# A change to a kernel

A Trainium2 kernel in raw Bass for eight cores. Each change is traced through the code before it is run; then its result is given, and at the end why.

## The kernel

This version passes the check below. Parts that the changes do not touch are left out, as marked.

~~~python
from contextlib import ExitStack
import numpy as np
import ml_dtypes
import concourse.bass as bass
import concourse.mybir as mybir
from concourse.bass_utils import run_bass_kernel_spmd
F32 = mybir.dt.float32
BF16 = mybir.dt.bfloat16
AX = mybir.AxisListType.X
AF = mybir.ActivationFunctionType
ALU = mybir.AluOpType
NT = 64
NQ = 32
KR = 4
NS = KR * NQ
LAST = (KR - 1) * NQ
EPS = 1e-5
ISQ = 1.0 / 32.0
NXN = 12
FOLD_AT = {2: 1, 3: 3, 4: 3, 5: 3, 6: 3, 7: 3}
def folds_before(g):
    return sum(n for k, n in FOLD_AT.items() if k < g)
def chunk_piece(q):
    a, b = q * 10 // 16, (q + 1) * 10 // 16
    return a if b > a and a < 16 else None
class Arena:
    def __init__(self, nc, at):
        self.nc, self.at = nc, at
    def new(self, name, shape, dt):
        size = int(np.prod(shape[1:])) * (2 if dt == BF16 else 4)
        t = self.nc.alloc_sbuf_tensor_at(name, shape, dt, offset=self.at)
        self.at += (size + 31) // 32 * 32
        return t
def landed(e, sems, i):
    n = len(sems)
    e.wait_ge(sems[i % n], 16 * (i // n + 1))
def out_rows(h):
    return np.concatenate([np.arange(128 * i + 64 * h, 128 * i + 64 * h + 64) for i in range(NT)])
def build():
    nc = bass.Bass("TRN2", target_bir_lowering=False)
    def dram_in(n, s, dt=F32):
        return nc.dram_tensor(n, s, dt, kind="ExternalInput").ap()
    def scratch(n, s, dt=F32):
        return nc.dram_tensor(n, s, dt, kind="Internal").ap()
    x_d = dram_in("x", [8192, 1024])
    wp0_d, wdT_d, wcN_d, wcT_d, wrT_d, wT_d, wq_d, wk_d, wvT_d = (
        dram_in(n, [1024, 1024]) for n in ("wp0", "wdT", "wcN", "wcT", "wrT", "wT", "wq", "wk", "wvT"))
    ldT_d = dram_in("ldT", [100, 4])
    da_d = dram_in("da", [100, 1024])
    luT_d = dram_in("luT", [4, 50])
    uaT_d = dram_in("uaT", [50, 1024])
    rows_d = dram_in("rows", [5, 1024])
    cf_d = dram_in("cf", [128, 280])
    cb_d = dram_in("cb", [128, 264], BF16)
    sc_xn3 = scratch("sc_xn3", [NT, 128, 1024], BF16)
    sc_x2 = scratch("sc_x2", [NQ, 128, 1024])
    sc_qT = scratch("sc_qT", [NQ, 128, 1024], BF16)
    sc_z = scratch("sc_z", [NQ, 128, 1024])
    out_d = nc.dram_tensor("out", [4096, 1024], F32, kind="ExternalOutput").ap()
    base = Arena(nc, (int(nc.sbuf_base) + 63) // 64 * 64)
    cf = base.new("cf_sb", [128, 280], F32)
    cb = base.new("cb_sb", [128, 264], BF16)
    s_eps = base.new("s_eps", [128, 1], F32)
    ident, ones_f = cf[:, 0:128], cf[:, 145:273]
    bqT, bkT, Dcol = cf[:, 128:136], cf[:, 136:144], cf[:, 144:145]
    sel2 = cf[0:2, 273:275]
    L_b, ones_b = cb[:, 0:128], cb[:, 131:259]
    half0, half1 = cb[:, 129:131], cb[:, 128:130]
    mv1 = base.new("mv1", [128, NT, 2], F32)
    r1 = base.new("r1", [128, NT], F32)
    nm1 = base.new("nm1", [128, NT], F32)
    bst = [base.new(f"bst{p}", [128, 12], F32) for p in range(4)]
    rp = base.new("rp", [128, 8, 2], F32)
    rsum = base.new("rsum", [128, 8], F32)
    s_row = base.new("s_row", [2, 512], F32)
    scol = base.new("scol", [128, 8], F32)
    mv2 = [base.new(f"mv2_{p}", [128, 4], F32) for p in range(2)]
    mv3 = [base.new(f"mv3_{p}", [128, 6], F32) for p in range(2)]
    mv4 = [base.new(f"mv4_{p}", [128, 4], F32) for p in range(2)]
    bqh = base.new("bqh", [128, 8, 2], BF16)
    c_col = base.new("c_col", [128, 8], F32)
    dotb = base.new("dotb", [128, 10], F32)
    kap = base.new("kap", [128, NQ], F32)
    nb = [base.new(f"nb{p}", [128, NQ], F32) for p in range(2)]
    l_run = base.new("l_run", [128, NQ], F32)
    mxs = base.new("mxs", [128, 4, 4], F32)
    al = base.new("al", [128, 4], F32)
    ls = base.new("ls", [128, 4], F32)
    rl = base.new("rl", [128, 4], F32)
    alp = base.new("alp", [128, 4], F32)
    W_eff = base.new("W_eff", [128, 8, 1024], BF16)
    bf_bc = base.new("bf_bc", [128, 1024], F32)
    zone1 = base.at
    z1 = Arena(nc, zone1)
    W_dd = z1.new("W_dd", [128, 8, 1024], BF16)
    WrT = z1.new("WrT", [128, 8, 1024], BF16)
    xr = [z1.new(f"xr{p}", [128, 1024], F32) for p in range(6)]
    A1_bc = z1.new("A1_bc", [128, 1024], F32)
    bd_bc = z1.new("bd_bc", [128, 1024], F32)
    zone2 = z1.at
    z2 = Arena(nc, zone2)
    R2 = z2.new("R2", [128, 1024], F32)
    BC = z2.new("BC", [128, 1024], F32)
    pass_at = z2.at
    p1 = Arena(nc, pass_at)
    Wp0 = p1.new("Wp0", [128, 8, 1024], BF16)
    WdT = p1.new("WdT", [128, 8, 1024], BF16)
    stage_at = p1.at
    stg = [p1.new(f"stg{p}", [128, 1024], F32) for p in range(2)]
    prod = nc.alloc_sbuf_tensor_at("prod", [128, 3712], F32, offset=stage_at)
    p1.at = stage_at + 3712 * 4
    xn_at = p1.at
    xn1 = [p1.new(f"xn1_{p}", [128, 1024], BF16) for p in range(NXN)]
    diag = nc.alloc_sbuf_tensor_at("diag", [128, 8, 128], F32, offset=xn_at)
    junk1 = nc.alloc_sbuf_tensor_at("junk1", [128, 512], F32, offset=xn_at + 4096)
    s_hi = nc.alloc_sbuf_tensor_at("s_hi", [128, 8, 128], BF16, offset=xn_at + 4 * 2048)
    s_lo = nc.alloc_sbuf_tensor_at("s_lo", [128, 8, 128], BF16, offset=xn_at + 5 * 2048)
    racc = p1.new("racc", [128, 3, 512], F32)
    wc_at = p1.at
    WcN = p1.new("WcN", [128, 8, 1024], BF16)
    WcT = p1.new("WcT", [128, 8, 1024], BF16)
    lo = Arena(nc, wc_at + 16384)
    ldT = lo.new("ldT_sb", [100, 4], BF16)
    luT = lo.new("luT_sb", [4, 50], BF16)
    da_sb = lo.new("da_sb", [100, 1024], BF16)
    uaT = lo.new("uaT_sb", [50, 1024], BF16)
    t1 = lo.new("t1", [4, 1024], BF16)
    t2 = lo.new("t2", [50, 1024], BF16)
    over1 = p1.at
    p2 = Arena(nc, pass_at)
    xnb = p2.new("xnb", [128, 1024], BF16)
    xnT = [p2.new(f"xnT{p}", [128, 8, 128], BF16) for p in range(5)]
    D_ = [p2.new(f"dl{p}", [128, 1024], F32) for p in range(2)]
    p2_at, p2.at = p2.at, stage_at
    E_ = [p2.new(f"ea{p}", [128, 1024], F32) for p in range(2)]
    u1b = p2.new("u1b", [128, 1024], F32)
    g_ = [p2.new(f"g{p}", [128, 1024], BF16) for p in range(2)]
    x1 = [p2.new(f"x1_{p}", [128, 1024], F32) for p in range(2)]
    x1b = [p2.new(f"x1b{p}", [128, 1024], F32) for p in range(2)]
    x2 = [p2.new(f"x2_{p}", [128, 1024], F32) for p in range(2)]
    xn3b = [p2.new(f"xn3b{p}", [128, 1024], BF16) for p in range(2)]
    assert p2.at <= wc_at, (p2.at, wc_at)
    p2b = Arena(nc, p2_at)
    xn2b = p2b.new("xn2b", [128, 1024], BF16)
    xn2T = [p2b.new(f"xn2T{p}", [128, 8, 128], BF16) for p in range(2)]
    sq3 = p2b.new("sq3", [128, 1024], BF16)
    Cs = p2b.new("Cs", [128, 1024], F32)
    assert p2b.at <= stage_at
    p2c = Arena(nc, wc_at)
    Wq = p2c.new("Wq", [128, 8, 1024], BF16)
    Wk = p2c.new("Wk", [128, 8, 1024], BF16)
    M = nc.alloc_sbuf_tensor_at("M", [128, 8, 1024], BF16, offset=zone1)
    qa = Arena(nc, zone1 + 16384)
    xqT = [qa.new(f"xqT{p}", [128, 8, 512], BF16) for p in range(2)]
    qo = [qa.new(f"qo{p}", [128, 4, 8, 128], BF16) for p in range(2)]
    bkB = qa.new("bkB", [128, 8, 128], BF16)
    c2b = qa.new("c2b", [128, 1024], F32)
    ch = [Arena(nc, zone2), Arena(nc, zone1)]
    KT = [ch[p].new(f"KT{p}", [128, 8, 2048], BF16) for p in range(2)]
    V = [ch[p].new(f"V{p}", [128, 16, 1024], BF16) for p in range(2)]
    assert ch[1].at <= zone2
    at = Arena(nc, ch[0].at)
    assert ch[0].at <= wc_at + 32768
    qT = [at.new(f"qT{p}", [128, 8, 128], BF16) for p in range(3)]
    P = [at.new(f"P{p}", [128, 2048], BF16) for p in range(2)]
    PT = [at.new(f"PT{p}", [128, 16, 128], BF16) for p in range(2)]
    bv_bc = at.new("bv_bc", [128, 1024], F32)
    zs = [at.new(f"zs{p}", [128, 1024], F32) for p in range(2)]
    zl = [at.new(f"zl{p}", [128, 1024], F32) for p in range(2)]
    xg = [nc.alloc_sbuf_tensor_at(f"xg{p}", [128, 4, 1024], BF16, offset=at.at - 16384 + p * 8192)
          for p in range(2)]
    junk2 = at.new("junk2", [128, 1024], BF16)
    lr = Arena(nc, zone2)
    WvT = lr.new("WvT", [128, 8, 1024], BF16)
    x2l = [lr.new(f"x2l{p}", [128, 1024], F32) for p in range(2)]
    x3 = [lr.new(f"x3_{p}", [128, 1024], F32) for p in range(2)]
    x3f = [lr.new(f"x3f{p}", [128, 1024], F32) for p in range(2)]
    ot = [lr.new(f"ot{p}", [128, 1024], F32) for p in range(2)]
    zn = [lr.new(f"zn{p}", [128, 1024], BF16) for p in range(2)]
    znT = [lr.new(f"znT{p}", [128, 8, 128], BF16) for p in range(2)]
    xn4 = [lr.new(f"xn4_{p}", [128, 1024], BF16) for p in range(2)]
    xn4T = [lr.new(f"xn4T{p}", [128, 8, 128], BF16) for p in range(2)]
    assert lr.at <= ch[0].at
    END = max(at.at, over1, p2c.at)
    assert END <= 229368, (END, at.at, over1, p2c.at)
    def banks(*named):
        with ExitStack() as st:
            return [st.enter_context(nc.psum_tensor(n, [128, 512 * k], F32)) for n, k in named]
    G0, G1, G2, Srow, G3, G4, G5, rot = banks(("G0", 1), ("G1", 1), ("G2", 1), ("Srow", 1), ("G3", 1),
                                              ("G4", 1), ("G5", 1), ("rot", 1))
    PF, Cc, PZ, PY = banks(("PF", 2), ("Cc", 2), ("PZ", 2), ("PY", 2))
    PCs, PU, LoA, LoB = banks(("PCs", 2), ("PU", 2), ("LoA", 2), ("LoB", 2))
    Pc2, Pc, Ps0, Mq0, Mq1, Mq2, Mq3 = banks(("Pc2", 2), ("Pc", 1), ("Ps0", 1), ("Mq0", 1), ("Mq1", 1),
                                             ("Mq2", 1), ("Mq3", 1))
    Mq = [Mq0, Mq1, Mq2, Mq3]
    PS, PV, EP = banks(("PS", 4), ("PV", 2), ("EP", 2))
    S = nc.alloc_semaphore
    def ring(n, k):
        return [S(f"{n}{p}") for p in range(k)]
    cb_ld, cf_ld, row_ld, eps_v = S("cb_ld"), S("cf_ld"), S("row_ld"), S("eps_v")
    lora_ld, wfold_ld, wc_ld = S("lora_ld"), S("wfold_ld"), S("wc_ld")
    stg_ld = ring("stg_ld", 2)
    stg_p = S("stg_p")
    wqk_ld, wv_ld, bv_ld = S("wqk_ld"), S("wv_ld"), S("bv_ld")
    lora_mm, lora_cp = S("lora_mm"), S("lora_cp")
    x_ld = ring("x_ld", 6)
    bs1_v, mv1_v, r1_s, nm1_v, xn1_s = S("bs1_v"), S("mv1_v"), S("r1_s"), S("nm1_v"), S("xn1_s")
    g02_mm, g35_mm = S("g02_mm"), S("g35_mm")
    ra_mm, rb_mm, rc_mm, ra_v, rb_v, rc_v = (S(n) for n in ("ra_mm", "rb_mm", "rc_mm", "ra_v", "rb_v", "rc_v"))
    f_mm, f_cp, r1a_s = S("f_mm"), S("f_cp"), S("r1a_s")
    srow_cp, scol_mm, scol_v, shl_v = S("srow_cp"), S("scol_mm"), S("scol_v"), S("shl_v")
    row_v, prod_v, rsum_v, diag_v = S("row_v"), S("prod_v"), S("rsum_v"), S("diag_v")
# ... lines 213 to 243 left out
    def product(t, out, lhs, rhs, sem):
        for h in range(2):
            for k in range(8):
                ins = t.matmul(out[:, h * 512:(h + 1) * 512], lhs(k), rhs(k, h), start=(k == 0), stop=(k == 7))
        ins.then_inc(sem, 1)
    def halves(w):
        return lambda k, h: w[:, k, h * 512:(h + 1) * 512]
    def tensor_lora(t):
        t.wait_ge(lora_ld, 64)
        for h in range(2):
            ins = t.matmul(LoA[0:4, h * 512:(h + 1) * 512], ldT[:, :], da_sb[:, h * 512:(h + 1) * 512],
                           start=True, stop=True)
        ins.then_inc(lora_mm, 1)
        t.wait_ge(lora_cp, 1)
        for h in range(2):
            ins = t.matmul(LoB[0:50, h * 512:(h + 1) * 512], luT[:, :], t1[:, h * 512:(h + 1) * 512],
                           start=True, stop=True)
        ins.then_inc(lora_mm, 1)
        t.wait_ge(lora_cp, 2)
    def tensor_lora_block(t, m):
        lo_ps = (LoA, LoB)[m % 2]
        if m >= 2:
            t.wait_ge(lora_cp, 2 + m - 1)
        for h in range(2):
            ins = t.matmul(lo_ps[:, h * 512:(h + 1) * 512], t2[:, m * 128:(m + 1) * 128],
                           uaT[:, h * 512:(h + 1) * 512], start=True, stop=True)
        ins.then_inc(lora_mm, 1)
    def tensor_pass1(t):
# ... lines 272 to 274 left out
        def block(ps, c0, n, i, row, col, first, last):
            xn = xn1[i % NXN]
            return t.matmul(ps[:, c0:c0 + n], xn[:, row * 128:(row + 1) * 128], xn[:, col * 128:col * 128 + n],
                            start=first, stop=last)
        def rows_0_1(i):
            t.wait_ge(xn1_s, i + 1)
            xn = xn1[i % NXN]
            block(G0, 0, 512, i, 0, 0, i == 0, i == NT - 1)
            block(G1, 0, 512, i, 0, 4, i == 0, i == NT - 1)
            block(G2, 0, 512, i, 1, 1, i == 0, i == NT - 1)
            t.matmul(Srow[0:2, :], half0, xn[:, 0:512], start=(i == 0), stop=False)
            return t.matmul(Srow[0:2, :], half1, xn[:, 512:1024], start=False, stop=(i == NT - 1))
        def rows_2_4(i):
            block(G3, 0, 512, i, 2, 2, i == 0, i == NT - 1)
            block(G4, 0, 512, i, 3, 3, i == 0, i == NT - 1)
            return block(G5, 0, 512, i, 4, 4, i == 0, i == NT - 1)
        def rotating(g, parts, sem):
            for row, col, c0, n in parts:
                for i in range(8 * g, 8 * g + 8):
                    ins = block(rot, c0, n, i, row, col, i == 8 * g, i == 8 * g + 7)
            ins.then_inc(sem, 1)
        def fold_half(u):
            m, h = u // 2, u % 2
            if u == 0:
                t.wait_ge(wfold_ld, 64)
            for k in range(8):
                ins = t.matmul(rot[:, :], Wp0[:, k, m * 128:(m + 1) * 128], WdT[:, k, h * 512:(h + 1) * 512],
                               start=(k == 0), stop=(k == 7))
            ins.then_inc(f_mm, 1)
        for g in range(8):
            nf = FOLD_AT.get(g, 0)
# ... lines 306 to 351 left out
    def column_sum(t):
        t.wait_ge(srow_cp, 1)
        t.wait_ge(cf_ld, 16)
        for j in range(4):
            ins = t.matmul(Srow[:, 2 * j:2 * j + 2], s_row[:, j * 128:(j + 1) * 128], sel2, start=True, stop=True)
        ins.then_inc(scol_mm, 1)
    def tensor_sums(t):
        t.wait_ge(shl_v, 2)
        t.wait_ge(row_v, 2)
        t.wait_ge(prod_v, 2)
        for h in range(2):
            for j, s_ in enumerate((s_hi, s_lo)):
                for k in range(8):
                    ins = t.matmul(PCs[:, h * 512:(h + 1) * 512], s_[:, k, :], WcT[:, k, h * 512:(h + 1) * 512],
                                   start=(j == 0 and k == 0), stop=(j == 1 and k == 7))
        ins.then_inc(cs_mm, 1)
    PRODS = []
# ... lines 369 to 374 left out
    def tensor_uc(t):
        started = [False, False]
        t.wait_ge(scol_v, 1)
        for j, (at_, first, n) in enumerate(PRODS):
            t.wait_ge(prod_v, j + 1)
            while n > 0:
                h = first // 512
                m = min(n, 512 * (h + 1) - first)
                t.matmul(PU[:, first:first + m], ones_f, prod[:, at_:at_ + m], start=not started[h], stop=False)
                started[h] = True
                at_, first, n = at_ + m, first + m, n - m
# ... lines 386 to 389 left out
    def tensor_delta(t, i):
        landed(t, xnT_ld, i)
        if i == 0:
            t.wait_ge(prod_v, 5)
            t.wait_ge(row_v, 5)
            t.wait_ge(f_cp, 16)
        else:
            t.wait_ge(zb_v, i)
        product(t, PZ, lambda k: xnT[i % 5][:, k, :], halves(W_dd), z_mm)
    def tensor_total(t, i):
        t.wait_ge(g_v, i + 1)
        if i == 0:
            t.wait_ge(r2_v, 1)
        else:
            t.wait_ge(cs_v, i)
        for h in range(2):
            ins = t.matmul(Cc[:, h * 512:(h + 1) * 512], ones_b, g_[i % 2][:, h * 512:(h + 1) * 512],
                           start=True, stop=True)
        ins.then_inc(c_mm, 1)
    def tensor_y(t, i):
        if i == 0:
            t.wait_ge(stg_p, 8)
            t.wait_ge(rc_v, 8)
            t.wait_ge(prod_v, 6)
# ... lines 414 to 425 left out
    def tensor_ffn(t, i):
        landed(t, xn2T_ld, i)
        if i == 0:
            t.wait_ge(stg_p, 16)
            t.wait_ge(bc_v, 1)
        else:
            t.wait_ge(x2_v, i)
        product(t, PF, lambda k: xn2T[i % 2][:, k, :], halves(W_eff), ff_mm)
# ... lines 434 to 516 left out
                t.wait_ge(z_v, n)
            for j in range(16):
                for h in range(2):
                    ins = t.matmul(PV[:, h * 512:(h + 1) * 512], PT[n % 2][:, j, :],
                                   V[r % 2][:, j, h * 512:(h + 1) * 512], start=(j == 0), stop=(j == 15))
            ins.then_inc(pv_mm, 1)
        def project(q):
            landed(t, znT_ld, q)
            if q == 0:
                t.wait_ge(wv_ld, 128)
            if q >= 2:
                t.wait_ge(ot_v, q - 1)
                t.wait_ge(x3_v, q)
            elif q == 1:
                t.wait_ge(x3_v, 1)
            product(t, EP, lambda k: znT[q % 2][:, k, :], halves(WvT), wv_mm)
        def ffn(q):
            landed(t, xn4T_ld, q)
            t.wait_ge(x3_v, min(q + 2, NQ))
            if q > 0:
                t.wait_ge(ot_v, q)
            product(t, EP, lambda k: xn4T[q % 2][:, k, :], halves(W_eff), f2_mm)
        for n in range(-2, NS + 3):
            if n + 2 < NS:
                scores(n + 2)
            if n - 3 >= LAST:
                ffn(n - 3 - LAST)
            if 0 <= n < NS:
                values(n)
            if LAST <= n - 1 < NS:
                project(n - 1 - LAST)
    def stats(v, src, st, bs_v, done, out, out_v):
        v.bn_stats(st[:, 0:6], src[:, 0:512]).then_inc(bs_v, 1)
        v.bn_stats(st[:, 6:12], src[:, 512:1024]).then_inc(bs_v, 1)
        v.wait_ge(bs_v, done)
        v.bn_aggr(out, st[:, :]).then_inc(out_v, 1)
    def vector_pass1(v):
        v.memset(s_eps[:, :], EPS).then_inc(eps_v, 1)
        v.memset(rp[:, :, :], 0.0).then_inc(eps_v, 1)
        def add_rot(g, j, mm, sem):
            v.wait_ge(mm, g + 1)
            if g == 0:
                v.tensor_copy(racc[:, j, :], rot[:, :]).then_inc(sem, 1)
            else:
                v.wait_ge(sem, g)
                v.tensor_add(racc[:, j, :], racc[:, j, :], rot[:, :]).then_inc(sem, 1)
        for b in range(NT // 2):
            for i in (2 * b, 2 * b + 1):
                landed(v, x_ld, i)
                stats(v, xr[i % 6], bst[i % 4], bs1_v, 2 * i + 2, mv1[:, i, :], mv1_v)
            if b >= 4 and b % 4 == 0:
                add_rot(b // 4 - 1, 0, ra_mm, ra_v)
            if b >= 5 and b % 4 == 1:
                add_rot(b // 4 - 1, 1, rb_mm, rb_v)
            if b >= 6 and b % 4 == 2:
                add_rot(b // 4 - 1, 2, rc_mm, rc_v)
            v.wait_ge(r1_s, 2 * b + 2)
            v.scalar_tensor_tensor(nm1[:, 2 * b:2 * b + 2], mv1[:, 2 * b:2 * b + 2, 0], -1.0, r1[:, 2 * b:2 * b + 2],
                                   ALU.mult, ALU.mult).then_inc(nm1_v, 2)
        def row_part(j, src, a, b, n):
            v.wait_ge(row_v, j)
            v.scalar_tensor_tensor(junk1[:, 0:n], src, 1.0, WcN[:, a, b * 128:b * 128 + n], ALU.mult, ALU.mult,
                                   accum_out=rp[:, a, ROWS_OF[a]:ROWS_OF[a] + 1]).then_inc(row_v, 1)
            ROWS_OF[a] += 1
        def product_part(j, src, a):
            at_, first, n = PRODS[j]
            v.tensor_mul(prod[:, at_:at_ + n], src, WcT[:, a, first:first + n]).then_inc(prod_v, 1)
        ROWS_OF = [0] * 8
        v.wait_ge(wc_ld, 64)
        v.wait_ge(stg_p, 16)
        v.wait_ge(g02_mm, 1)
        v.wait_ge(eps_v, 2)
        add_rot(7, 0, ra_mm, ra_v)
        product_part(0, G0[:, :], 0)
        product_part(1, G1[:, :], 0)
        product_part(2, G2[:, 128:512], 1)
        v.wait_ge(scol_mm, 1)
        v.tensor_copy(scol[:, 0:4], Srow[:, 0:8:2]).then_inc(scol_v, 1)
        v.tensor_copy(scol[:, 4:8], Srow[:, 1:8:2]).then_inc(scol_v, 1)
        v.wait_ge(scol_v, 2)
        v.tensor_copy(s_hi[:, :, :], scol[:, :].to_broadcast([128, 8, 128])).then_inc(shl_v, 1)
        v.wait_ge(shl_v, 1)
        v.tensor_sub(s_lo[:, :, :], scol[:, :].to_broadcast([128, 8, 128]), s_hi[:, :, :]).then_inc(shl_v, 1)
        add_rot(7, 1, rb_mm, rb_v)
        v.wait_ge(g35_mm, 1)
        product_part(3, G3[:, 128:512], 2)
        product_part(4, G4[:, 128:512], 3)
        product_part(5, G5[:, 128:512], 4)
        add_rot(7, 2, rc_mm, rc_v)
        row_part(0, G0[:, 128:512], 0, 1, 384)
        row_part(1, G1[:, :], 0, 4, 512)
        row_part(2, G2[:, :], 1, 1, 512)
        row_part(3, G3[:, :], 2, 2, 512)
        row_part(4, G4[:, :], 3, 3, 512)
        row_part(5, G5[:, :], 4, 4, 512)
        v.wait_ge(ra_v, 8)
        v.wait_ge(rb_v, 8)
        v.wait_ge(rc_v, 8)
        product_part(6, racc[:, 0, 0:384], 1)
        product_part(7, racc[:, 0, 384:512], 3)
        product_part(8, racc[:, 1, 0:256], 2)
        product_part(9, racc[:, 1, 384:512], 6)
        product_part(10, racc[:, 2, 128:384], 5)
        row_part(6, racc[:, 0, 0:384], 1, 5, 384)
        row_part(7, racc[:, 0, 384:512], 3, 7, 128)
        row_part(8, racc[:, 1, 0:256], 2, 6, 256)
        row_part(9, racc[:, 1, 256:512], 6, 6, 256)
        row_part(10, racc[:, 2, 0:384], 5, 5, 384)
        row_part(11, racc[:, 2, 384:512], 7, 7, 128)
        v.wait_ge(row_v, 12)
        v.tensor_add(rsum[:, :], rp[:, :, 0], rp[:, :, 1]).then_inc(rsum_v, 1)
        v.wait_ge(rsum_v, 1)
        for a in range(8):
            v.tensor_scalar_mul(diag[:, a, :], ident, rsum[:, a:a + 1]).then_inc(diag_v, 1)
    def vector_tables(v):
        v.wait_ge(row_ld, 80)
        v.wait_ge(cs_mm, 1)
        v.tensor_mul(BC[:, :], BC[:, :], PCs[:, :]).then_inc(bc_v, 1)
        v.wait_ge(uc_mm, 1)
        v.tensor_mul(R2[:, :], R2[:, :], PU[:, :]).then_inc(r2_v, 1)
    def vector_pass2(v):
        def x2_add(i):
            v.wait_ge(ff_mm, i + 1)
            v.wait_ge(x1b_p, i + 1)
            if i >= 2:
                if i - 2 < NT:
                    landed(v, x2_st, i - 2)
                v.wait_ge(xn3_s, i - 1)
            m = mv3[i % 2]
            v.scalar_tensor_tensor(x2[i % 2][:, :], PF[:, :], 1.0, x1b[i % 2][:, :], ALU.mult, ALU.add,
                                   accum_out=m[:, 0:1]).then_inc(x2_v, 1)
            v.wait_ge(x2_v, i + 1)
            v.scalar_tensor_tensor(m[:, 4:5], m[:, 0:1], -1.0 / 1048576.0, m[:, 0:1], ALU.mult,
                                   ALU.mult).then_inc(m3_v, 1)
            v.wait_ge(m3_v, i + 1)
            v.tensor_scalar_add(m[:, 4:5], m[:, 4:5], EPS).then_inc(e3_v, 1)
        def scaled(i):
            v.wait_ge(dl_s, i + 1)
            if i == 0:
                v.wait_ge(bc_v, 1)
            if i >= 2:
                v.wait_ge(y_mm, i - 1)
                v.wait_ge(c_mm, i - 1)
            v.tensor_mul(g_[i % 2][:, :], D_[i % 2][:, :], BC[:, :]).then_inc(g_v, 1)
        def x1_add(i):
            v.wait_ge(y_mm, i + 1)
            v.wait_ge(u_p, i + 1)
            if i >= 2:
                v.wait_ge(xn2_s, i - 1)
                v.wait_ge(x1b_p, i - 1)
            v.tensor_add(x1[i % 2][:, :], PY[:, :], E_[i % 2][:, :]).then_inc(x1_v, 1)
        def running(i):
            landed(v, x_ld, NT + i)
            if i == 0:
                v.tensor_copy(u1b[:, :], xr[(NT + i) % 6][:, :]).then_inc(u1_v, 1)
            else:
                v.wait_ge(cs_v, i)
                v.wait_ge(u_p, i)
                v.tensor_add(u1b[:, :], Cs[:, :], xr[(NT + i) % 6][:, :]).then_inc(u1_v, 1)
        def carry(i):
            v.wait_ge(c_mm, i + 1)
            if i == 0:
                v.tensor_copy(Cs[:, :], Cc[:, :]).then_inc(cs_v, 1)
            else:
                v.tensor_add(Cs[:, :], Cs[:, :], Cc[:, :]).then_inc(cs_v, 1)
        def shift3(i):
            v.wait_ge(r3b_s, i + 1)
            m = mv3[i % 2]
            v.scalar_tensor_tensor(m[:, 3:4], m[:, 0:1], -1.0 / 1024.0, m[:, 2:3], ALU.mult,
                                   ALU.mult).then_inc(nm3_v, 1)
        def stats2(i):
            v.wait_ge(x1_v, i + 1)
            stats(v, x1[i % 2], bst[2 + i % 2], bs2_v, 2 * i + 2, mv2[i % 2][:, 0:2], mv2_v)
        def delta_in(i):
            v.wait_ge(z_mm, i + 1)
            if i >= 2:
                v.wait_ge(da_p, i - 1)
            v.tensor_add(D_[i % 2][:, :], PZ[:, :], bd_bc[:, :]).then_inc(zb_v, 1)
        def shift2(i):
            v.wait_ge(r2b_s, i + 1)
            m = mv2[i % 2]
            v.scalar_tensor_tensor(m[:, 3:4], m[:, 0:1], -1.0, m[:, 2:3], ALU.mult, ALU.mult).then_inc(nm2_v, 1)
        def prepare_qk():
            v.tensor_copy(bqh[:, :, 0], bqT).then_inc(bq_v, 1)
            v.wait_ge(bq_v, 1)
            v.tensor_sub(bqh[:, :, 1], bqT, bqh[:, :, 0]).then_inc(bq_v, 1)
            v.tensor_mul(dotb[:, 0:8], bqT, bkT).then_inc(dot_v, 1)
            v.wait_ge(dot_v, 1)
            v.reduce_sum(dotb[:, 8:9], dotb[:, 0:8], AX).then_inc(dot_v, 1)
# ... lines 706 to 749 left out
    def vector_attention(v):
        def maxima(m, h):
            v.wait_ge(s_mm, 4 * m + 2 * h + 2)
            v.reduce_max(mxs[:, m % 4, h:h + 1], PS[:, h * 1024:(h + 1) * 1024], AX).then_inc(mx_v, 1)
# ... lines 754 to 769 left out
        def normalizer(m):
            r, q, c = m // NQ, m % NQ, m % 4
            if r == 0:
                return
            v.wait_ge(ex_s, m + 1)
            v.wait_ge(al_s, m - NQ + 1)
# ... lines 776 to 784 left out
        def sums(n):
            r, p = n // NQ, n % 2
            v.wait_ge(pv_mm, n + 1)
            if r == KR - 1:
# ... lines 789 to 792 left out
                v.scalar_tensor_tensor(zn[p][:, :], PV[:, :], rl[:, n % 4:n % 4 + 1], zl[p][:, :], ALU.mult,
                                       ALU.add).then_inc(z_v, 1)
                return
            if n >= 2:
                landed(v, z_st, n - 2)
# ... lines 798 to 803 left out
        def x3_add(q):
            v.wait_ge(wv_mm, q + 1)
            v.wait_ge(x2b_p, q + 1)
            if q >= 2:
                v.wait_ge(xn4_s, q - 1)
                v.wait_ge(x3f_p, q - 1)
            v.tensor_add(x3[q % 2][:, :], EP[:, :], x2l[q % 2][:, :]).then_inc(x3_v, 1)
            v.wait_ge(x3_v, q + 1)
            stats(v, x3[q % 2], bst[q % 2], bs4_v, 2 * q + 2, mv4[q % 2][:, 0:2], mv4_v)
        def shift4(q):
            v.wait_ge(r4b_s, q + 1)
            m = mv4[q % 2]
            v.scalar_tensor_tensor(m[:, 3:4], m[:, 0:1], -1.0, m[:, 2:3], ALU.mult, ALU.mult).then_inc(nm4_v, 1)
        def out_add(q):
            v.wait_ge(f2_mm, q + 1)
            v.wait_ge(x3f_p, q + 1)
            if q >= 2:
                landed(v, o_st, q - 2)
            v.tensor_add(ot[q % 2][:, :], EP[:, :], x3f[q % 2][:, :]).then_inc(ot_v, 1)
# ... lines 823 to 840 left out
    def inv_std(s, src, out, sem_a, sem_b, count, inc):
        s.activation(out, src, AF.Ln, bias=s_eps[:, :]).then_inc(sem_a, inc)
        s.wait_ge(sem_a, count)
        s.activation(out, out, AF.Exp, scale=-0.5).then_inc(sem_b, inc)
    def scalar_pass1(s):
# ... lines 846 to 851 left out
        def lora_block(m):
            s.wait_ge(lora_mm, 3 + m)
            s.copy(W_eff[:, m, :], (LoA, LoB)[m % 2][:, :]).then_inc(lora_cp, 1)
        def fold_copy(u):
            m, h = u // 2, u % 2
            s.wait_ge(f_mm, u + 1)
            s.copy(W_dd[:, m, h * 512:(h + 1) * 512], rot[:, :]).then_inc(f_cp, 1)
        fold = 0
        for b in range(NT // 2 + 4):
            if b < NT // 2:
# ... lines 862 to 864 left out
                for i in (2 * b, 2 * b + 1):
                    if i >= NXN:
                        s.wait_ge(rc_mm, (i - NXN) // 8 + 1)
                    s.activation(xn1[i % NXN][:, :], xr[i % 6][:, :], AF.Identity, bias=nm1[:, i:i + 1],
                                 scale=r1[:, i:i + 1]).then_inc(xn1_s, 1)
            if b < 2:
                for m in range(4 * b, 4 * b + 4):
# ... lines 872 to 885 left out
    def scalar_pass2(s):
        def normal1(i):
            landed(s, x_ld, NT + i)
            if i >= 1:
                landed(s, xnT_ld, i - 1)
            s.activation(xnb[:, :], xr[(NT + i) % 6][:, :], AF.Identity, bias=nm1[:, i:i + 1],
                         scale=r1[:, i:i + 1]).then_inc(xnb_s, 1)
        def softplus(i):
            s.wait_ge(zb_v, i + 1)
            s.activation(D_[i % 2][:, :], D_[i % 2][:, :], AF.Exp).then_inc(e_s, 1)
            s.wait_ge(e_s, i + 1)
            s.activation(D_[i % 2][:, :], D_[i % 2][:, :], AF.Ln, bias=1.0).then_inc(dl_s, 1)
        def decay(i):
            s.wait_ge(da_p, i + 1)
            s.activation(E_[i % 2][:, :], E_[i % 2][:, :], AF.Exp).then_inc(ea_s, 1)
        def normal2(i):
            s.wait_ge(mv2_v, i + 1)
            m = mv2[i % 2]
            inv_std(s, m[:, 1:2], m[:, 2:3], r2a_s, r2b_s, i + 1, 1)
            s.wait_ge(nm2_v, i + 1)
            if i >= 1:
                landed(s, xn2T_ld, i - 1)
            s.activation(xn2b[:, :], x1[i % 2][:, :], AF.Identity, bias=m[:, 3:4],
                         scale=m[:, 2:3]).then_inc(xn2_s, 1)
        def rstd3(i):
            m = mv3[i % 2]
            s.wait_ge(x2_v, i + 1)
            if i >= 1:
                s.wait_ge(q3_s, i)
            s.activation(sq3[:, :], x2[i % 2][:, :], AF.Square, accum_out=m[:, 1:2]).then_inc(q3_s, 1)
            s.wait_ge(q3_s, i + 1)
            s.wait_ge(e3_v, i + 1)
            s.activation(m[:, 2:3], m[:, 1:2], AF.Ln, bias=m[:, 4:5], scale=1.0 / 1024.0).then_inc(r3a_s, 1)
            s.wait_ge(r3a_s, i + 1)
            s.activation(m[:, 2:3], m[:, 2:3], AF.Exp, scale=-0.5).then_inc(r3b_s, 1)
        def normal3(i):
            s.wait_ge(nm3_v, i + 1)
            m = mv3[i % 2]
            if i >= 2:
                landed(s, xn3_st, i - 2)
            s.activation(xn3b[i % 2][:, :], x2[i % 2][:, :], AF.Identity, bias=m[:, 3:4],
                         scale=m[:, 2:3]).then_inc(xn3_s, 1)
        def fold_qk_copy(u):
            m, h = u // 2, u % 2
            s.wait_ge(m_mm, u + 1)
            ps = Mq[u % 2] if u < 8 else Mq[u % 4]
            s.copy(M[:, m, h * 512:(h + 1) * 512], ps[:, :]).then_inc(m_cp, 1)
# ... lines 933 to 940 left out
                decay(n + 3)
            if n >= 1:
                normal3(n - 1)
            if 0 <= n + 2 < NT:
                normal2(n + 2)
            if NT - 4 <= n < NT:
                fold_qk_copy(2 * (n - NT + 4))
                fold_qk_copy(2 * (n - NT + 4) + 1)
        for u in range(8, 16):
            fold_qk_copy(u)
    def scalar_queries(s):
        s.wait_ge(ccol_v, 2)
        for j in range(8):
            if j >= 2:
                landed(s, q_st, j - 2)
            for e in range(8):
                v_ = 8 * j + e
                s.wait_ge(q_mm, v_ + 1)
                s.activation(qo[j % 2][:, :, e, :], Mq[v_ % 4][:, :], AF.Identity, bias=c_col[:, e:e + 1],
                             scale=1.0).then_inc(q_cp, 1)
    def scalar_attention(s):
        def probs(m):
            r, q, c = m // NQ, m % NQ, m % 4
            s.wait_ge(nb_v, m + 1)
            if r > 0:
                s.activation(al[:, c:c + 1], nb[(r - 1) % 2][:, q:q + 1], AF.Exp, bias=nb[r % 2][:, q:q + 1],
                             scale=-1.0).then_inc(al_s, 1)
            if m >= 2:
                landed(s, PT_ld, m - 2)
            acc = l_run[:, q:q + 1] if r == 0 else ls[:, c:c + 1]
            s.activation(P[m % 2][:, :], PS[:, :], AF.Exp, bias=nb[r % 2][:, q:q + 1], scale=ISQ,
                         accum_out=acc).then_inc(ex_s, 1)
        def normal4(q):
            s.wait_ge(mv4_v, q + 1)
            m = mv4[q % 2]
            inv_std(s, m[:, 1:2], m[:, 2:3], r4a_s, r4b_s, q + 1, 1)
            s.wait_ge(nm4_v, q + 1)
            if q >= 2:
                landed(s, xn4T_ld, q - 2)
            s.activation(xn4[q % 2][:, :], x3[q % 2][:, :], AF.Identity, bias=m[:, 3:4],
                         scale=m[:, 2:3]).then_inc(xn4_s, 1)
        for n in range(-2, NS + 2):
            if LAST <= n - 2 < NS:
                normal4(n - 2 - LAST)
            if n + 2 < NS:
                probs(n + 2)
    def rows_of(w_d, k0, k1):
        return w_d[k0 * 128:k1 * 128, :].rearrange("(k p) c -> p k c", p=128)
    def gpsimd_pass1(g):
        for out, src in ((ldT, ldT_d), (da_sb, da_d), (luT, luT_d), (uaT, uaT_d)):
            g.dma_start(out=out[:, :], in_=src[:, :]).then_inc(lora_ld, 16)
        g.wait_ge(xn1_s, 2)
        for k in (0, 4):
            g.dma_start(out=Wp0[:, k:k + 4, :], in_=rows_of(wp0_d, k, k + 4)).then_inc(wfold_ld, 16)
        g.wait_ge(xn1_s, 8)
        for k in (0, 4):
            g.dma_start(out=WdT[:, k:k + 4, :], in_=rows_of(wdT_d, k, k + 4)).then_inc(wfold_ld, 16)
        g.wait_ge(lora_mm, 10)
        for j, (w, w_d, k) in enumerate(((WcT, wcT_d, 0), (WcT, wcT_d, 4), (WcN, wcN_d, 0), (WcN, wcN_d, 4))):
            g.wait_ge(xn1_s, 18 + 4 * j)
            g.dma_start(out=w[:, k:k + 4, :], in_=rows_of(w_d, k, k + 4)).then_inc(wc_ld, 16)
        g.wait_ge(cf_ld, 16)
        g.wait_ge(lora_cp, 10)
        def take(u):
            landed(g, stg_ld, u)
            if u < 8:
                g.tensor_scalar_mul(WrT[:, u, :], stg[u % 2][:, :], Dcol).then_inc(stg_p, 1)
            else:
                g.tensor_add(W_eff[:, u - 8, :], W_eff[:, u - 8, :], stg[u % 2][:, :]).then_inc(stg_p, 1)
        for u in range(16):
            src = (wrT_d, wT_d)[u // 8]
            k = u % 8
            g.wait_ge(xn1_s, 32 + 2 * u)
            if u >= 2:
                g.wait_ge(stg_p, u - 1)
            g.dma_start(out=stg[u % 2][:, :], in_=src[k * 128:(k + 1) * 128, :]).then_inc(stg_ld[u % 2], 16)
            if u >= 1:
                take(u - 1)
        take(15)
    def gpsimd_pass2(g):
        def decay_in(i):
            g.wait_ge(dl_s, i + 1)
            if i >= 2:
                g.wait_ge(x1_v, i - 1)
            g.tensor_mul(E_[i % 2][:, :], D_[i % 2][:, :], A1_bc[:, :]).then_inc(da_p, 1)
        def x1_bias(i):
            g.wait_ge(x1_v, i + 1)
            if i >= 2:
                g.wait_ge(x2_v, i - 1)
            g.tensor_add(x1b[i % 2][:, :], x1[i % 2][:, :], bf_bc[:, :]).then_inc(x1b_p, 1)
        def decay_out(i):
            g.wait_ge(ea_s, i + 1)
            if i == 0:
                g.wait_ge(r2_v, 1)
            g.tensor_mul(E_[i % 2][:, :], E_[i % 2][:, :], R2[:, :]).then_inc(t_p, 1)
        def with_x(i):
            g.wait_ge(u1_v, i + 1)
            g.wait_ge(t_p, i + 1)
            g.tensor_add(E_[i % 2][:, :], E_[i % 2][:, :], u1b[:, :]).then_inc(u_p, 1)
        for n in range(-3, NT):
            if n + 3 < NT:
                if n == -3:
                    g.wait_ge(uc_mm, 1)
                    g.wait_ge(row_ld, 80)
                decay_in(n + 3)
            if 0 <= n + 1 < NT:
                x1_bias(n + 1)
            if n + 3 < NT:
                decay_out(n + 3)
                with_x(n + 3)
            if 4 <= n < 20:
                k = (n - 4) // 2
                w, w_d = ((Wq, wq_d), (Wk, wk_d))[n % 2]
                g.dma_start(out=w[:, k, :], in_=w_d[k * 128:(k + 1) * 128, :]).then_inc(wqk_ld, 16)
    def load_v(g, c, j):
        g.dma_start(out=V[c % 2][:, j, :], in_=sc_xn3[16 * c + j, :, :]).then_inc(V_ld[c % 2], 16)
    def load_qT(g, m):
        if m >= 3:
            g.wait_ge(s_mm, 4 * (m - 2))
        if m < NQ and m % 4 == 0:
            landed(g, q_st, m // 4)
        g.dma_start(out=qT[m % 3][:, :, :], in_=sc_qT[m % NQ, :, :]).then_inc(qT_ld[m % 3], 16)
    def gpsimd_queries(g):
        for p in range(2):
            g.wait_ge(xn3_st[p], 16 * NT // 2)
        g.wait_ge(c_done, 1)
        g.wait_ge(c2_done, 1)
        for j in range(8):
            if j >= 2:
                g.wait_ge(kq_v, 4 * (j - 1))
            for h in range(2):
                g.dma_start(out=xg[j % 2][64 * h:64 * h + 64, :, :],
                            in_=sc_xn3[8 * j + h:8 * j + 8:2, 0:64, :].rearrange("a p c -> p a c")
                            ).then_inc(xg_ld[j % 2], 16)
            load_v(g, 0, 2 * j)
            load_v(g, 0, 2 * j + 1)
            if j >= 1:
                g.wait_ge(q_cp, 8 * j)
                g.dma_start(out=sc_qT[4 * j - 4:4 * j, :, :].rearrange("a p c -> p a c"),
                            in_=qo[(j - 1) % 2][:, :, :, :]).then_inc(q_st[(j - 1) % 2], 16)
        load_qT(g, 0)
        load_qT(g, 1)
        load_qT(g, 2)
        g.wait_ge(q_cp, 64)
        g.dma_start(out=sc_qT[28:32, :, :].rearrange("a p c -> p a c"),
                    in_=qo[1][:, :, :, :]).then_inc(q_st[1], 16)
        g.wait_ge(kap_v, 1)
        g.dma_start(out=bv_bc[:, :], in_=rows_d[4:5, :].to_broadcast([128, 1024])).then_inc(bv_ld, 16)
    def gpsimd_attention(g):
        def x2_load(q):
            if q >= 2:
                g.wait_ge(x3_v, q - 1)
            if q == 0:
                g.wait_ge(pv_mm, LAST)
                for p in range(2):
                    g.wait_ge(x2_st[p], 16 * NT // 2)
            g.dma_start(out=x2l[q % 2][:, :], in_=sc_x2[q, :, :]).then_inc(x2l_ld[q % 2], 16)
        for n in range(-2, NS + 4):
            r, q = n // NQ, n % NQ
            if 0 <= n - 1 < LAST:
                g.wait_ge(z_v, n)
                g.dma_start(out=sc_z[(n - 1) % NQ, :, :], in_=zs[(n - 1) % 2][:, :]).then_inc(z_st[(n - 1) % 2], 16)
            if 0 <= n and n + 3 < NS:
                load_qT(g, n + 3)
            if NQ <= n + 1 < NS:
                g.wait_ge(z_v, n)
                landed(g, z_st, n + 1 - NQ)
                g.dma_start(out=zl[(n + 1) % 2][:, :], in_=sc_z[(n + 1) % NQ, :, :]).then_inc(zl_ld[(n + 1) % 2], 16)
            if 0 <= n < LAST and chunk_piece(q) is not None:
                if chunk_piece(q) == 0 and r == 0:
                    g.wait_ge(q_cp, 64)
                    for p in range(2):
                        g.wait_ge(q_st[p], 64)
                elif chunk_piece(q) == 0:
                    g.wait_ge(pv_mm, NQ * r)
                load_v(g, r + 1, chunk_piece(q))
            if n == LAST:
                g.wait_ge(pv_mm, LAST)
                for k in range(8):
                    g.dma_start(out=WvT[:, k, :], in_=wvT_d[k * 128:(k + 1) * 128, :]).then_inc(wv_ld, 16)
            if LAST <= n < NS:
                x2_load(n - LAST)
                g.wait_ge(alp_v, n - LAST + 1)
                landed(g, zl_ld, n - NQ)
                g.tensor_scalar_mul(zl[n % 2][:, :], zl[n % 2][:, :], alp[:, n % 4:n % 4 + 1]).then_inc(zp_p, 1)
                if n == LAST:
                    g.wait_ge(bv_ld, 16)
                landed(g, x2l_ld, n - LAST)
                g.tensor_add(x2l[n % 2][:, :], x2l[n % 2][:, :], bv_bc[:, :]).then_inc(x2b_p, 1)
            if LAST <= n - 3 < NS:
                k = n - 3 - LAST
                g.wait_ge(ot_v, k + 1)
                g.dma_start(out=out_d[k * 128:(k + 1) * 128, :], in_=ot[k % 2][:, :]).then_inc(o_st[k % 2], 16)
            if LAST <= n - 2 < NS:
                k = n - 2 - LAST
                g.wait_ge(x3_v, k + 1)
                if k >= 2:
                    g.wait_ge(ot_v, k - 1)
                g.tensor_add(x3f[k % 2][:, :], x3[k % 2][:, :], bf_bc[:, :]).then_inc(x3f_p, 1)
        for p in range(2):
            g.wait_ge(o_st[p], 16 * NQ // 2)
    def load_x(y, l):
        if 6 <= l < NT + 6:
            y.wait_ge(xn1_s, l - 5)
        elif l >= NT + 6:
            y.wait_ge(u1_v, l - NT - 5)
        i = l % NT
        y.dma_start(out=xr[l % 6][:, :], in_=x_d[i * 128:(i + 1) * 128, :]).then_inc(x_ld[l % 6], 16)
    def sync_pass1(y):
        load_x(y, 0)
        load_x(y, 1)
        y.dma_start(out=cb[:, :], in_=cb_d[:, :]).then_inc(cb_ld, 16)
        for l in range(2, 6):
            load_x(y, l)
        y.dma_start(out=cf[:, :], in_=cf_d[:, :]).then_inc(cf_ld, 16)
        for l in range(6, NT):
            load_x(y, l)
            if 20 <= l < 25:
                dst, r = ((A1_bc, 0), (R2, 1), (BC, 1), (bd_bc, 2), (bf_bc, 3))[l - 20]
                y.dma_start(out=dst[:, :], in_=rows_d[r:r + 1, :].to_broadcast([128, 1024])).then_inc(row_ld, 16)
    def sync_pass2(y):
        def flip1(i):
            y.wait_ge(xnb_s, i + 1)
            if i == 0:
                y.wait_ge(f_mm, 16)
            if i >= 5:
                y.wait_ge(y_mm, i - 4)
            y.dma_start_transpose(out=xnT[i % 5][:, :, :], in_=xnb[:, :]).then_inc(xnT_ld[0], 16)
        def flip2(i):
            y.wait_ge(xn2_s, i + 1)
            if i >= 2:
                y.wait_ge(ff_mm, i - 1)
            y.dma_start_transpose(out=xn2T[i % 2][:, :, :], in_=xn2b[:, :]).then_inc(xn2T_ld[0], 16)
        for l in range(NT, NT + 6):
            load_x(y, l)
        for n in range(-6, NT + 1):
            if n >= 1:
                i = n - 1
                y.wait_ge(x2_v, i + 1)
                y.dma_start(out=sc_x2[i // 2, 64 * (i % 2):64 * (i % 2) + 64, :],
                            in_=x2[i % 2][0:64, :]).then_inc(x2_st[i % 2], 16)
            if n + 6 < NT:
                flip1(n + 6)
# ... lines 1184 to 1191 left out
    def flip_keys(y, c, j):
        y.dma_start_transpose(out=KT[c % 2][:, :, j * 128:(j + 1) * 128],
                              in_=sc_xn3[16 * c + j, :, :]).then_inc(KT_ld[c % 2], 16)
    def sync_queries(y):
        y.wait_ge(y_mm, NT)
        for p in range(2):
            y.wait_ge(xn3_st[p], 16 * NT // 2)
        for j in range(8):
            if j >= 2:
                y.wait_ge(q_mm, 8 * (j - 1))
            for i in range(8):
                y.dma_start_transpose(out=xqT[j % 2][:, :, i * 64:(i + 1) * 64],
                                      in_=sc_xn3[8 * j + i, 0:64, :]).then_inc(xqT_ld[j % 2], 16)
            flip_keys(y, 0, 2 * j)
            flip_keys(y, 0, 2 * j + 1)
    def sync_attention(y):
        def flip_p(n):
            y.wait_ge(ex_s, n + 1)
            if n >= 2:
                y.wait_ge(pv_mm, n - 1)
            else:
                y.wait_ge(kap_v, 1)
            y.dma_start_transpose(out=PT[n % 2][:, :, :], in_=P[n % 2][:, :]).then_inc(PT_ld[n % 2], 16)
        def flip_xn4(q):
            y.wait_ge(xn4_s, q + 1)
            if q >= 2:
                y.wait_ge(f2_mm, q - 1)
            y.dma_start_transpose(out=xn4T[q % 2][:, :, :], in_=xn4[q % 2][:, :]).then_inc(xn4T_ld[q % 2], 16)
        def flip_z(q):
            y.wait_ge(z_v, LAST + q + 1)
            if q >= 2:
                y.wait_ge(wv_mm, q - 1)
            y.dma_start_transpose(out=znT[q % 2][:, :, :], in_=zn[q % 2][:, :]).then_inc(znT_ld[q % 2], 16)
        for n in range(-1, NS + 2):
            if n + 1 < NS:
                flip_p(n + 1)
            r, q = n // NQ, n % NQ
            if 0 <= n < LAST and chunk_piece(q) is not None:
                if chunk_piece(q) == 0 and r == 0:
                    y.wait_ge(q_cp, 64)
                    for p in range(2):
                        y.wait_ge(q_st[p], 64)
                elif chunk_piece(q) == 0:
                    y.wait_ge(s_mm, 4 * NQ * r)
                flip_keys(y, r + 1, chunk_piece(q))
            if LAST <= n - 2 < NS:
                flip_xn4(n - 2 - LAST)
            if LAST <= n < NS:
                flip_z(n - LAST)
    with nc.Block() as blk:
        @blk.tensor
        def _(t):
            tensor_pass1(t)
            tensor_sums(t)
            tensor_pass2(t)
            tensor_queries(t)
            tensor_attention(t)
        @blk.vector
        def _(v):
            vector_pass1(v)
            vector_pass2(v)
            vector_queries(v)
            vector_attention(v)
        @blk.scalar
        def _(s):
            scalar_pass1(s)
            scalar_pass2(s)
            scalar_queries(s)
            scalar_attention(s)
        @blk.gpsimd
        def _(g):
            gpsimd_pass1(g)
            gpsimd_pass2(g)
            gpsimd_queries(g)
            gpsimd_attention(g)
        @blk.sync
        def _(y):
            sync_pass1(y)
            sync_pass2(y)
            sync_queries(y)
            sync_attention(y)
            for p in range(2):
                y.wait_ge(o_st[p], 16 * NQ // 2)
    return nc
def make_inmaps(inputs):
    f32 = np.float32
    bf = ml_dtypes.bfloat16
    def arr(n):
        return np.asarray(inputs[n], f32)
    x = arr("L0_attn_a_x")
    Wp = arr("L0_attn_a_W_proj")
    ct = np.ascontiguousarray
    rows = np.stack([arr("L0_attn_a_A").reshape(1024), arr("L0_attn_a_Bp").reshape(1024),
                     arr("L0_attn_a_b_delta").reshape(1024), arr("L0_ffn_b").reshape(1024),
                     arr("L0_attn_b_bv").reshape(1024)])
    cf = np.zeros((128, 280), f32)
    cf[:, 0:128] = np.eye(128)
    cf[:, 128:136] = arr("L0_attn_b_bq").reshape(8, 128).T
    cf[:, 136:144] = arr("L0_attn_b_bk").reshape(8, 128).T
    cf[:, 144] = arr("L0_attn_a_D").reshape(1)[0]
    cf[:, 145:273] = 1.0
    cf[0, 273] = 1.0
    cf[1, 274] = 1.0
    shared = dict(
        wp0=ct(Wp[0:1024, :]), wdT=ct(arr("L0_attn_a_W_delta").T), wcN=ct(Wp[2048:3072, :]),
        wcT=ct(Wp[2048:3072, :].T), wrT=ct(Wp[3072:4096, :].T), wT=ct(arr("L0_ffn_W").T),
        wq=ct(arr("L0_attn_b_Wq")), wk=ct(arr("L0_attn_b_Wk")), wvT=ct(arr("L0_attn_b_Wv").T),
        ldT=ct(arr("L0_ffn_lora_down").T), da=ct(arr("L0_ffn_down_aux")), luT=ct(arr("L0_ffn_lora_up").T),
        uaT=ct(arr("L0_ffn_up_aux").T), rows=ct(rows), cf=cf,
    )
    in_maps = []
    for c in range(8):
        b, h = c // 2, c % 2
        nat = np.concatenate([np.arange(64 * h, 64 * h + 64), np.arange(64 * (1 - h), 64 * (1 - h) + 64)])
        cb = np.zeros((128, 264), bf)
        cb[:, 0:128] = (nat[:, None] <= nat[None, :]).astype(bf)
        cb[:, 129] = 1
        cb[:, 131:259] = 1
        im = dict(shared)
        im["x"] = ct(x[b].reshape(NT, 128, 1024)[:, nat, :].reshape(8192, 1024))
        im["cb"] = cb
        in_maps.append(im)
    return in_maps
def kernel(**inputs):
    in_maps = make_inmaps(inputs)
    nc = build()
    res = run_bass_kernel_spmd(nc, in_maps, core_ids=list(range(8)))
    out = np.empty((4, 8192, 1024), np.float32)
    for c in range(8):
        out[c // 2, out_rows(c % 2)] = np.asarray(res.results[c]["out"], np.float32)
    return out
~~~

## The check

Each version is built for the chip and then run in the instruction-level simulator with its race detector on. The run must end, and the outputs must be finite and agree with the reference within bounds. A version can fail by a data race, a semaphore race, a deadlock, NaN or inf, wrong values, a read of memory that it has not written, or a refusal by the build. The simulator fills memory that was never written with NaN and refuses most reads of bytes that still belong to an earlier tile. The race detector takes semaphore waits and drains, with what follows from them, as order. Queue order serves between TensorE's matmuls and transposes, except in the row-tile case below; on another engine it does not order a compute instruction's write after an earlier compute instruction's read, whatever the distance. It also counts as data races, when nothing orders them, two engines on one PSUM bank and 32-partition quadrant, reads included; two matmuls from different row tiles of one tiling mode into one bank and quadrant; and two Pool instructions in which different Q7 cores both read or both write the same 16 partitions, the cores being counted from each operand's start partition. A wait on an engine's compute instruction covers its earlier compute instructions. Most reads of SBUF or PSUM bytes last written under another tensor's name are refused, padding included.

## Change 1, to the kernel above

~~~diff
--- before.py
+++ after.py
@@ -106,15 +106,15 @@
     Wp0 = p1.new("Wp0", [128, 8, 1024], BF16)
     WdT = p1.new("WdT", [128, 8, 1024], BF16)
     stage_at = p1.at
+    prod = nc.alloc_sbuf_tensor_at("prod", [128, 3712], F32, offset=stage_at - 3712 * 4)
     stg = [p1.new(f"stg{p}", [128, 1024], F32) for p in range(2)]
-    prod = nc.alloc_sbuf_tensor_at("prod", [128, 3712], F32, offset=stage_at)
-    p1.at = stage_at + 3712 * 4
     xn_at = p1.at
     xn1 = [p1.new(f"xn1_{p}", [128, 1024], BF16) for p in range(NXN)]
     diag = nc.alloc_sbuf_tensor_at("diag", [128, 8, 128], F32, offset=xn_at)
     junk1 = nc.alloc_sbuf_tensor_at("junk1", [128, 512], F32, offset=xn_at + 4096)
     s_hi = nc.alloc_sbuf_tensor_at("s_hi", [128, 8, 128], BF16, offset=xn_at + 4 * 2048)
     s_lo = nc.alloc_sbuf_tensor_at("s_lo", [128, 8, 128], BF16, offset=xn_at + 5 * 2048)
+    p1.at = stage_at + 38 * 1024 + 512
     racc = p1.new("racc", [128, 3, 512], F32)
     wc_at = p1.at
     WcN = p1.new("WcN", [128, 8, 1024], BF16)
@@ -132,12 +132,12 @@
     xnT = [p2.new(f"xnT{p}", [128, 8, 128], BF16) for p in range(5)]
     D_ = [p2.new(f"dl{p}", [128, 1024], F32) for p in range(2)]
     p2_at, p2.at = p2.at, stage_at
+    x2 = [p2.new(f"x2_{p}", [128, 1024], F32) for p in range(2)]
     E_ = [p2.new(f"ea{p}", [128, 1024], F32) for p in range(2)]
     u1b = p2.new("u1b", [128, 1024], F32)
     g_ = [p2.new(f"g{p}", [128, 1024], BF16) for p in range(2)]
     x1 = [p2.new(f"x1_{p}", [128, 1024], F32) for p in range(2)]
     x1b = [p2.new(f"x1b{p}", [128, 1024], F32) for p in range(2)]
-    x2 = [p2.new(f"x2_{p}", [128, 1024], F32) for p in range(2)]
     xn3b = [p2.new(f"xn3b{p}", [128, 1024], BF16) for p in range(2)]
     assert p2.at <= wc_at, (p2.at, wc_at)
     p2b = Arena(nc, p2_at)
@@ -583,7 +583,7 @@
             v.tensor_mul(prod[:, at_:at_ + n], src, WcT[:, a, first:first + n]).then_inc(prod_v, 1)
         ROWS_OF = [0] * 8
         v.wait_ge(wc_ld, 64)
-        v.wait_ge(stg_p, 16)
+        v.wait_ge(f_mm, 16)
         v.wait_ge(g02_mm, 1)
         v.wait_ge(eps_v, 2)
         add_rot(7, 0, ra_mm, ra_v)
@@ -1007,17 +1007,21 @@
                 g.tensor_scalar_mul(WrT[:, u, :], stg[u % 2][:, :], Dcol).then_inc(stg_p, 1)
             else:
                 g.tensor_add(W_eff[:, u - 8, :], W_eff[:, u - 8, :], stg[u % 2][:, :]).then_inc(stg_p, 1)
-        for u in range(16):
+        def ask(u):
             src = (wrT_d, wT_d)[u // 8]
             k = u % 8
-            g.wait_ge(xn1_s, 32 + 2 * u)
             if u >= 2:
                 g.wait_ge(stg_p, u - 1)
             g.dma_start(out=stg[u % 2][:, :], in_=src[k * 128:(k + 1) * 128, :]).then_inc(stg_ld[u % 2], 16)
-            if u >= 1:
-                take(u - 1)
-        take(15)
-    def gpsimd_pass2(g):
+        for u in range(2):
+            g.wait_ge(xn1_s, 46 + 2 * u)
+            ask(u)
+        for u in range(8):
+            g.wait_ge(xn1_s, 50 + 2 * u)
+            take(u)
+            ask(u + 2)
+        return ask, take
+    def gpsimd_pass2(g, ask, take):
         def decay_in(i):
             g.wait_ge(dl_s, i + 1)
             if i >= 2:
@@ -1048,6 +1052,11 @@
             if n + 3 < NT:
                 decay_out(n + 3)
                 with_x(n + 3)
+            if n < 0:
+                for u in ((8, 9, 10), (11, 12, 13), (14, 15))[n + 3]:
+                    take(u)
+                    if u + 2 < 16:
+                        ask(u + 2)
             if 4 <= n < 20:
                 k = (n - 4) // 2
                 w, w_d = ((Wq, wq_d), (Wk, wk_d))[n % 2]
@@ -1260,8 +1269,8 @@
             scalar_attention(s)
         @blk.gpsimd
         def _(g):
-            gpsimd_pass1(g)
-            gpsimd_pass2(g)
+            ask, take = gpsimd_pass1(g)
+            gpsimd_pass2(g, ask, take)
             gpsimd_queries(g)
             gpsimd_attention(g)
         @blk.sync
~~~

### Trace

1. Hunks in order.
 - `prod` moves from `stage_at` to `stage_at - 14848`, `stg` stays at `stage_at`, and `xn_at` moves down to `stage_at + 8192`. `diag`, `junk1`, `s_hi` and `s_lo` move with it. `p1.at` is set to `stage_at + 39424`.
 - `x2` becomes the first tensor at `stage_at` in pass 2. `E_`, `u1b`, `g_`, `x1` and `x1b` move up 8192 bytes.
 - The vector's `wait_ge(stg_p, 16)` becomes `wait_ge(f_mm, 16)`.
 - GpSimd staging splits into `ask` and `take`. Units 0..7 are taken in pass 1 and 8..15 in pass 2 at n = -3..-1. The pass 1 `xn1_s` thresholds change.
 - The block passes `ask, take` on.

2. Layout in bytes, from `stage_at`.
 - Before: `prod` ended at 14848, `xn1` at 39424 and `racc` at 45568.
 - After: `stg` 0..8192, `xn1` 8192..32768, hole to 39424, `racc` 39424..45568. `38 * 1024 + 512` is 39424, so `wc_at` and all later addresses are unchanged.
 - Pass 2: `x2` 0..8192, `E_` ..16384, `u1b` ..20480, `g_` ..24576, `x1` ..32768, `x1b` ..40960, `xn3b` ..45056. The assert against 45568 holds, and there is no growth.

3. `prod` over `WdT`. With P = `pass_at`, `WdT` is P+16384..32768 and `prod` is P+17920..32768. The last `WdT` readers are the `fold_half` matmuls, each ending in `ins.then_inc(f_mm, 1)`. `FOLD_AT` sums to 1+3·5 = 16, so `v.wait_ge(f_mm, 16)` covers every read. The load of `WdT` is ordered too, because the PE waited on `wfold_ld` 64 before fold 0. `product_part` writes each piece before PE reads it behind `prod_v`.

4. Can `f_mm` 16 hang? The vector now stops there before `add_rot(7, 0, ...)`, so `ra_v`, `rb_v` and `rc_v` stay at 7. Folds and rotating blocks share the bank `rot`. If a fold of group 7 came after a rotating block of group 7, it would need `ra_v` 8 and the two would wait for ever. Their order inside the group is in the left-out lines of `tensor_pass1`, and the lines of `scalar_pass1` that call `fold_copy` are left out as well. The printed part shows only that the vector waits on `g02_mm` before `add_rot(7, 0)`. With the three folds ahead of the group's rotating blocks, the count reaches 16 using only `rc_v` 7 and `f_cp`, and `rc_v` 7 is given at b = 30. No printed line closes the cycle, so this stays an open risk.

5. What the removed `stg_p` 16 wait protected. It kept `prod` off live `stg` bytes, and these are now disjoint. The other consumers have their own waits: `tensor_y(0)` on `stg_p` 8 for `WrT`, and `tensor_ffn(0)` on `stg_p` 16 for `W_eff`.

6. `xn1` overlays. `diag` lies on slots 0 and 1, `junk1` on slot 2, `s_hi` and `s_lo` on slots 4 and 5, the same offsets relative to `xn_at` as before. Tiles 56..63 sit in slots 8..11 and 0..3. `junk1` and `diag` are written after `add_rot(7, 2, rc_mm, rc_v)` has waited for `rc_mm` 8, past the last rotating read. `s_hi` and `s_lo` lie on tiles 52 and 53 of group 6, whose rotating reads ended by `rc_mm` 7; `scol_mm` and `g02_mm` come before those writes. The remaining row reads are in the group 6 work, ahead of PE's group 7 rotating. Closed.

7. Staging in pass 1. `ask(0)` waits for `xn1_s` 46 and `ask(1)` for 48. Then `take(0)`, `ask(2)` at 50, up to `take(7)`, `ask(9)` at 64, and 64 is exactly the final count. For `ask(2)` the wait is `stg_p` 1, so slot 0 is refilled only after `take(0)` has read it; for `ask(9)` it is `stg_p` 8. One load per slot is in flight, and `landed` asks 16·(u//2+1), so the shared count is safe. `wait_ge(lora_cp, 10)` still precedes the adds into `W_eff`.

8. Staging in pass 2. n = -3 takes 8, 9, 10 and asks 10, 11, 12. n = -2 takes 11, 12, 13 and asks 13, 14, 15. n = -1 takes 14, 15. All 16 units appear once. `take(8)` adds into `W_eff[:, 0, :]`; operands are SBUF at partition 0, legal for GpSimd, and the units touch different rows of `W_eff`.

9. Does `tensor_ffn(0)`, waiting for `stg_p` 16, block the path to `take(15)`? Before it, GpSimd needs `x1_v` 1, `dl_s` 3, `ea_s` 3 and `u1_v` 3. `x1_v` 1 comes from `tensor_y(0)`, which needs only `stg_p` 8, already given in pass 1. `u1_v` 3 needs `cs_v` 2, that is `tensor_total(1)`, and `dl_s` 3 needs `tensor_delta(2)`. The PE interleaving is left out. The printed loops run those helpers ahead: `flip1(n + 6)` and `decay(n + 3)` against `normal2(n + 2)`. Nothing printed puts `ffn(0)` before `delta(2)` or `total(1)`.

10. `x2` on `stg`. `x2_add(0)` waits for `ff_mm` 1, that matmul waited for `stg_p` 16, and each `take` had waited for its load. No `stg` access follows. Closed for both slots.

11. `E_` on `diag`, `junk1` and `xn1`. `decay_in(0)` waits for `uc_mm` 1, and for `dl_s` 1, which follows the vector's `zb_v`. The vector's `junk1` and `diag` writes precede `delta_in(0)` in its stream, and a wait on its later instruction covers them. The PE read of `diag` is left out; the printed loop in `tensor_uc` never sets `stop`, so its closing lines, before `uc_mm`, are where the sum ends. Nothing printed contradicts that.

12. `u1b` on `s_hi` and `s_lo`. Their reader on PE is `tensor_sums`, run before `tensor_pass2`. In the old layout `u1b` covered `prod` bytes 8192..12288, which `tensor_uc` reads later on the same PE, so `running(0)` had to follow that read; TensorE matmuls complete in program order, as the Trainium skill states in its TensorE page, so the earlier reads are covered.

13. `g_`, `x1` and `x1b`. `scaled(0)` waits for `bc_v`, itself after `cs_mm`, so old `xn1` bytes are dead. `x1_add(0)` follows `y_mm` 1. `x1b[1]` covers the first 1536 bytes of `racc`; `x1_bias(1)` waits for `x1_v` 2, which covers the vector's earlier reads of `racc`.

14. The pass 2 tensors now under `prod`: `D_[1]` at P+16384..20480, then `xn2b`, `xn2T`, `sq3`, `Cs`. `carry(0)` waits for `c_mm` 1, and `tensor_total(0)` waits for `r2_v`, which followed `uc_mm`. `xn2b`, `xn2T` and `sq3` come after `x1_v` and so after that too. `D_[1]` is first written by `delta_in(1)` after `z_mm` 2. With `tensor_uc` ahead of `tensor_delta(1)` on PE, that wait covers the `prod` reads; the order is in left-out lines of `tensor_pass2`. `D_[0]` ends at P+16384 and misses `prod`.

15. Weighing. Addresses, counts, slot reuse and the new owners of old bytes close on printed lines. Two points rest on left-out order: `f_mm` 16 against `rot` in group 7, ranked first because it would hang, and `D_[1]` against `tensor_uc`, a possible race. No printed line makes either fail. The riskiest new access is `product_part` writing `prod` over `WdT`, closed by `v.wait_ge(f_mm, 16)`. The forecast is a pass, with the hang as the main alternative.

Verdict before the run: it passes the check (chance of passing: 63 in 100).

### Result

The version deadlocked.

~~~text
DeadlockException: Deadlock detected!
simulate(): machine quiescent with 5 timeline(s) still parked — deadlock:
  Core 0: DVE waits for PE, PE waits for DVE.
  Core 0: DVE is stuck at I-16454 (EventSemaphore, just after kernel.py:574): f_mm (Sem134) is 14 and must be >= 16. PE I-1295 (Matmult, kernel.py:301) would add 1, but comes 8 instructions after I-1287, where PE is stuck; 1 more instruction would add to it.
  Core 0: PE is stuck at I-1287 (EventSemaphore, just before kernel.py:301): ra_v (Sem131) is 7 and must be >= 8. DVE I-16459 (TensorTensor, kernel.py:562) would add 1, but comes 5 instructions after I-16454, where DVE is stuck.
  Core 0: ACT is stuck at I-21882 (EventSemaphore, just before kernel.py:858): f_mm (Sem134) is 14 and must be >= 15. PE I-1295 (Matmult, kernel.py:301) would add 1, but comes 8 instructions after I-1287, where PE is stuck; 1 more instruction would add to it.
  Core 0: SP is stuck at I-26682 (EventSemaphore, just before kernel.py:1177): xnb_s (Sem149) is 0 and must be >= 1. ACT I-21887 (Activation, kernel.py:891) would add 1, but comes 5 instructions after I-21882, where ACT is stuck; 63 more instructions would add to it.
  Core 0: PL is stuck at I-24543 (EventSemaphore, just before kernel.py:1029): uc_mm (Sem146) is 0 and must be >= 1. PE I-1445 (Matmult, kernel.py:388) would add 1, but comes 158 instructions after I-1287, where PE is stuck.
~~~

## Trying a fix

Step 4 found it. DVE wants `f_mm` 16 and has 14; PE, before fold 14, wants `ra_v` 8, given only by the later `add_rot(7, 0)`. All `rot` additions must precede the wait, which must precede `prod`. Step 15's `D_[1]` risk gets `uc_mm` 1.

~~~diff
--- before.py
+++ after.py
@@ -584,8 +584,10 @@
         ROWS_OF = [0] * 8
         v.wait_ge(wc_ld, 64)
-        v.wait_ge(f_mm, 16)
         v.wait_ge(g02_mm, 1)
         v.wait_ge(eps_v, 2)
         add_rot(7, 0, ra_mm, ra_v)
+        add_rot(7, 1, rb_mm, rb_v)
+        add_rot(7, 2, rc_mm, rc_v)
+        v.wait_ge(f_mm, 16)
         product_part(0, G0[:, :], 0)
         product_part(1, G1[:, :], 0)
@@ -598,10 +600,8 @@
         v.wait_ge(shl_v, 1)
         v.tensor_sub(s_lo[:, :, :], scol[:, :].to_broadcast([128, 8, 128]), s_hi[:, :, :]).then_inc(shl_v, 1)
-        add_rot(7, 1, rb_mm, rb_v)
         v.wait_ge(g35_mm, 1)
         product_part(3, G3[:, 128:512], 2)
         product_part(4, G4[:, 128:512], 3)
         product_part(5, G5[:, 128:512], 4)
-        add_rot(7, 2, rc_mm, rc_v)
         row_part(0, G0[:, 128:512], 0, 1, 384)
         row_part(1, G1[:, :], 0, 4, 512)
@@ -690,4 +690,6 @@
         def delta_in(i):
             v.wait_ge(z_mm, i + 1)
+            if i == 1:
+                v.wait_ge(uc_mm, 1)
             if i >= 2:
                 v.wait_ge(da_p, i - 1)
~~~

The three additions release `rot` before DVE waits for `f_mm` 16, and no `prod` write precedes the last `WdT` read. Counts stay the same. The added `uc_mm` wait keeps `D_[1]` off bytes of `prod` still being read; it could hang only if PE needed `zb_v` 2 or a later increment of DVE, directly or through another engine, before `tensor_uc` ends, which is unlikely. The left-out order around `rb_mm` and `rc_mm`, and the pass 2 staging, remain the risks, so a pass is likely but not certain. Chance of passing: 77 in 100.

The patched version passed the check.

The run confirms that the cycle is gone and the check passes; the patched version was not run on a chip. It cures the fault, but may order more than needed. "All `rot` additions must precede the wait" says more than the message, which shows only `ra_v` 8 owed. Moving `add_rot(7, 1, ...)` and `add_rot(7, 2, ...)` and adding the `uc_mm` wait rest on guesses about left-out lines, and none of the three was tested alone.

## Why change 1 failed

The rule comes from the code and the message: in one engine's stream, a wait may not stand ahead of an increment that its own count needs, directly or through another engine. The emptying of `rot` was such an increment for the last folds.

In the passing kernel that place held `v.wait_ge(stg_p, 16)`, whose count came from GpSimd without any group 7 evacuation by the vector.

A chip would hang too: the waits are real semaphore waits, and the Trainium skill, in Debugging Trainium Hangs, names unsatisfiable waits as a cause.

The trace in hindsight. Step 4 is where it went wrong. It raised the right cycle ("If a fold of group 7 came after a rotating block of group 7, it would need `ra_v` 8 and the two would wait for ever") and then reasoned from the convenient order: "With the three folds ahead of the group's rotating blocks". The printed code did not support that order and hinted at another. `fold_half` itself holds no wait for a free `rot`, so its caller must wait on whoever emptied the bank last. Three folds and three rotating sums in each of groups 3 to 7 suggest interleaving, and the new wait stood ahead of all three group 7 evacuations, so any interleaving was fatal. The exact order is in unprinted lines, but the odds in step 15 should have leaned to the hang. Step 15 also counts too few open points when it says that two rest on left-out order: step 9 leans on the left-out PE interleaving, and step 11 on the left-out PE read of `diag`. The result fits interleaving: `folds_before(7)` is 13, so exactly one fold of group 7 had run when PE stopped.

Step 3 is right that the wait orders `prod` after the `WdT` reads; whether the wait can be met was left to step 4. The second risk of step 15, `D_[1]`, was not shown to be a fault. The patched version guards it with `uc_mm` 1, so its pass does not tell whether the left-out order already did.

To carry over. When a wait is replaced by one on another engine's count, list what the waiting engine still owes that producer after the wait, above all evacuations of a PSUM bank that the counted work shares.
